# A change to a kernel

A Trainium2 kernel in raw Bass. Each change is traced through the code before it is run; then its result is given, and at the end why.

## The inputs

The reference program's inputs, by name, type and shape:

~~~text
L0_attn_query: float32 [1, 1024, 256]
L0_attn_kv_k: float32 [32, 128, 256]
L0_attn_kv_v: float32 [32, 128, 256]
L0_attn_Wq: float32 [256, 256]
L0_attn_Wo: float32 [256, 256]
L0_ffn_router_w: float32 [8, 256]
L0_ffn_w1: float32 [8, 256, 64]
L0_ffn_w2: float32 [8, 64, 256]
L0_ffn_w3: float32 [8, 256, 64]
L0_c: float32 [1, 256]
L0_wmod: float32 [256, 1536]
L1_attn_key: float32 [2, 256, 256]
L1_attn_value: float32 [2, 256, 256]
L1_attn_Wqkv: float32 [768, 256]
L1_attn_Wproj: float32 [256, 256]
L1_attn_bproj: float32 [256]
L1_ffn_ln1_w: float32 [256]
L1_ffn_ln2_w: float32 [256]
L1_ffn_wq: float32 [256, 2048]
L1_ffn_wk: float32 [256, 2048]
L1_ffn_wv: float32 [256, 2048]
L1_ffn_wo: float32 [2048, 256]
L1_ffn_gate_w: float32 [16, 256]
L1_ffn_eg_w: float32 [16, 176, 256]
L1_ffn_eu_w: float32 [16, 176, 256]
L1_ffn_ed_w: float32 [16, 256, 176]
L1_ffn_sg_w: float32 [352, 256]
L1_ffn_su_w: float32 [352, 256]
L1_ffn_sd_w: float32 [256, 352]
L1_c: float32 [1, 256]
L1_wmod: float32 [256, 1536]
~~~

## The kernel

This version passes the check below. Parts that the changes do not touch are left out, as marked.

~~~python
from contextlib import ExitStack
import numpy as np
import concourse.bass as bass
from concourse import mybir
F32 = mybir.dt.float32
BF16 = mybir.dt.bfloat16
F32R = mybir.dt.float32r
ALU = mybir.AluOpType
ACT = mybir.ActivationFunctionType
AX = mybir.AxisListType
P = 128
T = 1024
TT = T // P
D = 256
DC = D // P
H = 16
HD = 16
QH = 512
STRIP = 64
MROWS = 3
LOW_K, MROW = 32, 48
SROWS = MROW + MROWS
QMAX_ROWS = STRIP + SROWS
class Room:
    def __init__(self, nc, ctx, tag, cleared):
        self.nc, self.ctx, self.tag, self.cleared, self.sems = nc, ctx, tag, cleared, []
        ctx.callback(self.end)
    def end(self):
        for s in self.cleared:
            self.nc.release_semaphore(s)
        numbers = [s.num for s in self.sems]
        self.nc.clear_and_free_semaphores(self.sems)
        self.cleared[:] = [self.nc.alloc_semaphore(name=f"{self.tag}_held{n}", num=n) for n in numbers]
    def sb(self, name, shape, dt=F32):
        return self.ctx.enter_context(self.nc.sbuf_tensor(f"{self.tag}_{name}", shape, dt))
    def sem(self, name):
        self.sems.append(self.nc.alloc_semaphore(name=f"{self.tag}_{name}"))
        return self.sems[-1]
    def block(self):
        return self.ctx.enter_context(self.nc.Block())
CLEARED = []
def send_rows(eng, strips, rows, sources, h, per_strip, loaded):
    at = HD * (h % 8)
    for n in strips:
        cols = slice(0, T) if per_strip is None else slice(n * per_strip, (n + 1) * per_strip)
        for m, src in enumerate(sources):
            row = STRIP * n + HD * m
            eng.dma_start(rows[row:row + HD, :].bitcast(F32), src[at:at + HD, h // 8, cols].bitcast(F32)).then_inc(loaded, 16)
# ... lines 49 to 54 stand in the diff
        self.psum, self.ident, self.o_dram, self.den_dram, self.w_dram = psum, ident, o_dram, den_dram, w_dram
        self.o_stored, self.o_full, self.o_out, self.s1_free, self.chunks = o_stored, o_full, o_out, s1_free, chunks
        self.o, self.gate, self.x, self.bias_dram = o, gate, x, bias_dram
        sb, sem = room.sb, room.sem
        self.o4 = sb("o4", [P, DC, 4, T])
        self.w = sb("w", [P, DC, D])
        self.w_direct = sb("w_direct", [P, 2, D + 1])
        self.den4 = sb("den4", [P, 2, 4, P])
        self.den = sb("den", [P, 2, P])
        self.rec = sb("rec", [P, 2, P])
        self.rec_wide = sb("rec_wide", [P, T])
        self.rec_token = sb("rec_token", [P, self.STEPS])
        self.bias = sb("bias", [P, D]) if bias_dram is not None else None
        parts = range(len(self.PARTS))
        self.den_loaded, self.sums_loaded, self.den_steps, self.sum_steps = (
            [sem(f"{n}{i}") for i in parts] for n in ("den_loaded", "sums_loaded", "den_steps", "sum_steps"))
        self.rec_ready, self.rec_stored, self.wide_loaded, self.o_ready = (
            [sem(f"{n}{i}") for i in parts] for n in ("rec_ready", "rec_stored", "wide_loaded", "o_ready"))
        self.w_clear, self.w_loaded, self.w_gated, self.sel_ready = sem("w_clear"), sem("w_loaded"), sem("w_gated"), sem("sel_ready")
        self.out_full, self.out_free, self.token_ready = sem("out_full"), sem("out_free"), sem("token_ready")
        self.bias_loaded, self.bias_scaled, self.bias_done = (
            (sem(n) for n in ("bias_loaded", "bias_scaled", "bias_done")) if bias_dram is not None else (None, None, None))
    def rows(self, n):
        lo, hi, c = self.PARTS[n]
        return slice(0, HD * (hi - lo))
# ... lines 80 to 89 stand in the diff
        sp.dma_start(self.w_direct[32 * g:32 * g + HD, :, 0:D],
                     self.w_dram[HD * DIRECT[0]:HD * H, :].rearrange("(h d) n -> d h n", d=HD)).then_inc(self.w_loaded, 16)
    def store_reciprocals(self, sp, n):
        lo, hi, c = self.PARTS[n]
# ... lines 94 to 122 stand in the diff
            first = self.den4[rows, n, 0, :] if g == 1 else self.den[rows, n, :]
            pool.tensor_tensor(self.den[rows, n, :], first, self.den4[rows, n, g, :], ALU.add).then_inc(self.den_steps[n], 1)
        pool.wait_ge(self.den_steps[n], 3)
    def add_sums(self, pool, n, strips):
        rows, c = self.rows(n), self.PARTS[n][2]
        pool.wait_ge(self.sums_loaded[n], 64 * (1 + n))
        for g in strips:
            if g > 1:
                pool.wait_ge(self.sum_steps[n], g - 1)
            first = self.o4[rows, c, 0, :] if g == 1 else self.o[rows, c, :]
            pool.tensor_tensor(self.o[rows, c, :], first, self.o4[rows, c, g, :], ALU.add).then_inc(self.sum_steps[n], 1)
# ... lines 134 to 140 stand in the diff
        pool.memset(self.w_direct[:, :, 0:D], 0.0).then_inc(self.w_clear, 1)
# ... lines 142 to 148 stand in the diff
    def scale_bias(self, pool):
        pool.wait_ge(self.bias_loaded, 16)
        pool.tensor_tensor(self.bias[:, :], self.bias[:, :], self.gate, ALU.mult).then_inc(self.bias_scaled, 1)
        pool.wait_ge(self.bias_scaled, 1)
    def add_bias(self, pool, i):
        pool.tensor_tensor(self.x[:, 4 * i:4 * i + 4, :], self.x[:, 4 * i:4 * i + 4, :],
                           self.bias[:, :].unsqueeze(1).broadcast_to([P, 4, D]), ALU.add).then_inc(self.bias_done, 1)
        pool.wait_ge(self.bias_done, i + 1)
    def select(self, dve):
        by_strip = self.ident[:, :].rearrange("p (g r) -> p r g", r=32)
        for n in range(2):
            dve.tensor_reduce(self.w_direct[:, n, D:D + 1], by_strip[:, HD:HD + 1, :], AX.X, ALU.add).then_inc(self.sel_ready, 1)
    def reciprocals(self, dve, n):
        rows = self.den_rows(n)
        dve.wait_ge(self.den_steps[n], 3)
        dve.reciprocal(self.rec[rows, n, :], self.den[rows, n, :]).then_inc(self.rec_ready[n], 1)
    def is_pair(self, k):
        return self.PAIRS <= k < self.PAIRS + 4
    def tile_of(self, k):
        return k if k < 8 else k - 8 if k < self.PAIRS else k - self.PAIRS
    def add_out(self, dve, k):
        bank = k % 4
        dve.wait_ge(self.out_full, k + 1)
        if k == 0 and self.bias is not None:
            dve.wait_ge(self.bias_done, 2)
        if self.is_pair(k):
            i = k - self.PAIRS
            dve.wait_ge(self.out_free, 8 + 2 * i + 2 if i < 2 else 2 * i + 2)
            dve.tensor_tensor(self.x[:, 2 * i:2 * i + 2, :], self.x[:, 2 * i:2 * i + 2, :],
                              self.psum[:, bank, :].rearrange("p (a n) -> p a n", n=D), ALU.add).then_inc(self.out_free, 1)
            return
        t = self.tile_of(k)
        dve.reciprocal(self.rec_token[:, k:k + 1], self.psum[:, bank, D:D + 1]).then_inc(self.token_ready, 1)
        dve.wait_ge(self.token_ready, k + 1 - (4 if k >= self.PAIRS else 0))
        if k >= 8:
            dve.wait_ge(self.out_free, t + 1 if k < self.PAIRS else self.PAIRS + t // 2 + 1)
        dve.scalar_tensor_tensor(self.x[:, t, :], self.psum[:, bank, 0:D], self.rec_token[:, k:k + 1], self.x[:, t, :],
                                 ALU.mult, ALU.add).then_inc(self.out_free, 1)
    def product(self, pe, k):
        bank = k % 4
        if k == 0:
            pe.wait_ge(self.s1_free, self.chunks)
            pe.wait_ge(self.w_gated, 2)
            pe.wait_ge(self.sel_ready, 2)
        if k >= 4:
            pe.wait_ge(self.out_free, k - 3)
        if self.is_pair(k):
# ... lines 196 to 199 left out
            deep = self.rows(1)
            for a in range(2):
                token, out = slice((2 * i + a) * P, (2 * i + a + 1) * P), self.psum[:, bank, a * D:(a + 1) * D]
# ... lines 203 to 207 left out
        pe.wait_ge(self.o_full, 2 * DIRECT[n] + t // 4 + 1)
        pe.matmul(self.psum[:, bank, 0:D + 1], self.o_out[:, 2 * n + t // 4, (t % 4) * P:(t % 4 + 1) * P], self.w_direct[:, n, :],
                  start=True, stop=True).then_inc(self.out_full, 1)
class Attention:
    def __init__(self, nc, ctx, psum, ident, ident_bf, tag, nkt, nb, o_dram, k_dram=None, v_dram=None, v_sb=None):
        self.nc, self.psum, self.ident, self.ident_bf, self.nkt, self.nb = nc, psum, ident, ident_bf, nkt, nb
        self.k_dram, self.v_dram, self.v_sb, self.o_dram = k_dram, v_dram, v_sb, o_dram
# ... lines 215 to 223 left out
        self.us = 2 * H
# ... lines 225 to 228 left out
        if k_dram is not None:
            self.k_in = sb("k_in", [P, self.per_strip], F32)
            self.v_in = sb("v_in", [P, nkt * HD], F32)
        self.k_rows = sb("k_rows", [P, nb, self.per_strip], F32R)
        self.q_rows = sb("q_rows", [P, nb, T], F32R)
        self.v_ext = sb("v_ext", [P, nb, nkt, 32], F32)
        self.probs = sb("probs", [P, self.pring, QH], F32)
        self.o_out = sb("o_out", [P, 4, QH], F32)
        self.max_part = sb("max_part", [P, 2, 4, self.nch], F32)
        self.zeros = sb("zeros", [P, nkt * HD], F32)
# ... lines 239 to 241 left out
        self.q_max = sb("q_max", [P, 2, QH], F32R)
# ... lines 243 to 265 left out
        self.o_stored = [sem(f"o_stored{b}") for b in range(2)]
    def merging(self, den_dram, o, w_dram, gate, x, bias_dram=None):
        return Merge(self.room, self.psum, self.ident, self.o_dram, den_dram, self.o_stored, self.o_full, self.o_out,
                     self.s1_free, self.chunks, o, w_dram, gate, x, bias_dram)
    def out_buffer(self, u):
        return u - 2 * DIRECT[0] if u >= 2 * DIRECT[0] else u % 2
    def steps_after(self, u, g):
        if self.groups >= 8:
            s = (u - 2 * DIRECT[1]) * self.groups + g - 6
# ... lines 275 to 277 left out
        s = (u - 2 * DIRECT[1]) * self.groups + g + 1
# ... lines 279 to 283 left out
    def strip_of(self, j, rows):
        return slice(STRIP * (j % 2), STRIP * (j % 2) + rows)
    def load_k(self, sp, h):
        keys = self.k_dram[HD * h:HD * h + HD, :]
        for n in range(2):
            part = keys[:, n * self.per_strip:(n + 1) * self.per_strip]
            at = STRIP * n
            sp.dma_start(self.k_in[at:at + 2 * HD, :],
                         part.unsqueeze(0).broadcast_to([2, HD, self.per_strip])).then_inc(self.k_loaded, 16)
# ... lines 293 to 295 left out
    def split_keys(self, pool, h):
        b = h % self.nb
        pool.wait_ge(self.k_loaded, 64 * (h + 1))
        pool.tensor_tensor(self.k_rows[:, b, :], self.k_in[:, :], self.zeros[:, 0:1].broadcast_to([P, self.per_strip]),
                           ALU.add).then_inc(self.k_high, 1)
        pool.wait_ge(self.k_high, h + 1)
        for s in range(2):
            low = slice(STRIP * s + LOW_K, STRIP * s + MROW)
# ... lines 304 to 306 left out
    def copy_v(self, pool, h):
        b = h % self.nb
        if self.v_sb is None:
            pool.wait_ge(self.v_loaded, 16 * (h + 1))
            v = self.v_in[:, :].rearrange("p (k d) -> p k d", d=HD)
# ... lines 312 to 315 left out
        z = self.zeros[:, :].rearrange("p (k d) -> p k d", d=HD)
        pool.tensor_tensor(self.v_ext[:, b, :, 0:HD], v, z, ALU.add).then_inc(self.v_ready, 1)
    def clear(self, pool):
# ... lines 319 to 322 left out
        pool.memset(self.v_ext[:, :, :, HD:HD + 1], 1.0).then_inc(self.v_const, 1)
    def prefetch(self, block):
        @block.gpsimd
        def _(pool):
            pool.memset(self.k_in[:, :], 1.0).then_inc(self.k_set, 1)
            pool.wait_ge(self.k_set, 1)
            pool.memset(self.zeros[:, :], 0.0).then_inc(self.zeros_ready, 1)
            pool.wait_ge(self.zeros_ready, 1)
            self.clear(pool)
            self.split_keys(pool, 0)
        @block.sync
        def _(sp):
            sp.wait_ge(self.k_set, 1)
            self.load_k(sp, 0)
            self.load_v(sp, 0)
            sp.wait_ge(self.k_split, 2)
            self.load_k(sp, 1)
    def prepare(self, block):
        @block.gpsimd
        def _(pool):
            pool.memset(self.zeros[:, :], 0.0).then_inc(self.zeros_ready, 1)
            pool.memset(self.k_rows[:, :, :].bitcast(F32), 1.0).then_inc(self.k_set, 1)
            self.clear(pool)
    def run(self, block, load_q, q_loads, merge):
        psum, nkt, nb, steps, groups, group, us = self.psum, self.nkt, self.nb, self.steps, self.groups, self.group, self.us
        q_rows, k_rows = self.q_rows, self.k_rows
        ahead = steps + self.shift
        raw = self.v_sb is None
        first_heads = min(nb, 3)
        in_slots = sum(len(self.steps_after(u, g)) for u in range(us) for g in range(groups))
        def heads_split(u):
            return min(H, self.early + u + 1, nb + u // 2)
        @block.sync
        def _(sp):
            sp.wait_ge(self.q_set, 1)
            if not raw:
                sp.wait_ge(self.k_set, 1)
            for h in range(first_heads):
                load_q(sp, (0,), q_rows[:, h, :], k_rows[:, h, :], h, self.q_loaded[h])
            got = first_heads
            if raw:
                sp.wait_ge(self.v_ready, 1)
                self.load_v(sp, 1)
                for h in range(2, self.early + 1):
                    sp.wait_ge(self.k_split, 2 * h)
                    self.load_k(sp, h)
                    sp.wait_ge(self.v_ready, h)
# ... lines 370 to 378 stand in the diff
                while sent < min(H, heads_split(u) + 1):
                    sp.wait_ge(self.k_split, 2 * sent)
                    self.load_k(sp, sent)
                    sp.wait_ge(self.v_ready, sent)
                    self.load_v(sp, sent)
                    sent += 1
                if u == 2:
                    merge.load_weights(sp)
# ... lines 387 to 404 stand in the diff
        def _(pool):
            def split_max(u):
                n = u % 2
                pool.wait_ge(self.neg_ready, u + 1)
                if u >= 2:
                    pool.wait_ge(self.turned, u - 1)
                bf = self.max_bf[:, n, :, :, :]
                neg = self.neg_max[:, n, :].unsqueeze(2).broadcast_to([P, 4, 2])
                rest = self.max_rest[:, :].unsqueeze(2).broadcast_to([P, 4, 2])
                zero = self.zeros[:, 0:8].rearrange("p (t s) -> p t s", s=2)
                pool.tensor_tensor(bf[:, :, :, MROW], neg, zero, ALU.add).then_inc(self.max_steps, 1)
                pool.wait_ge(self.max_steps, u * 3 + 1)
                pool.tensor_tensor(self.max_rest[:, :], self.neg_max[:, n, :], bf[:, :, 0, MROW], ALU.subtract).then_inc(self.max_steps, 1)
                pool.wait_ge(self.max_steps, u * 3 + 2)
                pool.tensor_tensor(bf[:, :, :, MROW + 1], rest, zero, ALU.add).then_inc(self.max_steps, 1)
                pool.wait_ge(self.max_steps, u * 3 + 3)
                pool.tensor_tensor(bf[:, :, :, MROW + 2], rest, bf[:, :, :, MROW + 1], ALU.subtract).then_inc(self.max_ready, 1)
                pool.wait_ge(self.max_ready, u + 1)
            pool.wait_ge(self.zeros_ready, 1)
            pool.wait_ge(self.v_const, 2)
            pool.wait_ge(self.turn_const, 1)
            merge.clear_weights(pool)
            self.copy_v(pool, 0)
            for h in range(1, self.early):
                if raw:
                    self.split_keys(pool, h)
                self.copy_v(pool, h)
            done = self.early
            split_max(0)
            for u in range(us):
                if u + 1 < us:
                    split_max(u + 1)
                for h in range(done, heads_split(u)):
                    self.copy_v(pool, h)
                    if raw:
                        self.split_keys(pool, h)
                done = heads_split(u)
                if u == 6 and merge.bias is not None:
                    merge.scale_bias(pool)
                if u in (8, 9) and merge.bias is not None:
# ... lines 445 to 455 stand in the diff
            merge.add_sums(pool, 1, (1, 2, 3))
            merge.scale(pool, 1)
        @block.tensor
        def _(pe):
            def first_wait(n):
                u, c = n // steps, n % steps
                if n >= 2:
                    pe.wait_ge(self.s1_free, n - 1)
                if c == 0 and u % 2 == 0:
                    h = u // 2
                    pe.wait_ge(self.q_loaded[h % nb], 16 * q_loads * (h // nb + 1))
                    if raw:
                        pe.wait_ge(self.k_split, 2 * h + 2)
            def first_half(n, s):
                u, c = n // steps, n % steps
                b, half, qt, ch = (u // 2) % nb, u % 2, c // self.nch, c % self.nch
                q0, k0 = half * QH + qt * P, ch * 512
                rows = self.strip_of(s, MROW)
                return pe.matmul(psum[:, 2 * (n % 2) + s, :], q_rows[rows, b, q0:q0 + P], k_rows[rows, b, k0:k0 + 512],
                                 start=True, stop=True)
            def bank_free(u, n):
                if n < self.ring:
                    u, n = u - 1, n + nkt + 1
                if u < 0:
                    return
                if n - self.ring == self.turn_at:
                    if u + 1 < us:
                        pe.wait_ge(self.row_ready, u + 2)
                else:
                    j = n - self.ring - (n - self.ring > self.turn_at)
                    pe.wait_ge(self.exp_done, u * nkt + j + 1)
            def turn_maxima(u):
                b, half, bank = (u // 2) % nb, u % 2, self.bank_of(self.turn_at)
                bank_free(u - 1, self.turn_at)
                if u == 0:
                    pe.wait_ge(self.turn_const, 2)
                pe.matmul(psum[0:QMAX_ROWS, bank, :], self.ident_r[0:STRIP + MROW, 0:QMAX_ROWS],
                          q_rows[0:STRIP + MROW, b, half * QH:(half + 1) * QH], start=True, stop=False)
                pe.wait_ge(self.max_ready, u + 1)
                for t in range(4):
                    parts = self.max_bf[:, u % 2, t, :, :].rearrange("p s r -> p (s r)")
                    mm = pe.matmul(psum[0:QMAX_ROWS, bank, t * P:(t + 1) * P], parts[:, 0:QMAX_ROWS], self.ident_bf[:, :], start=False, stop=(t == 3))
                mm.then_inc(self.turned, 1)
            def pv_group(u, n):
                b = (u // 2) % nb
                pe.wait_ge(self.exp_done, u * nkt + group * (n + 1))
                if n == 0:
# ... lines 503 to 514 left out
            def second_chunk(u, j):
                b, k0, rows = (u // 2) % nb, (j // 2) * P, self.strip_of(j, SROWS)
                pe.matmul(psum[:, self.bank_of(self.filling(j)), :], k_rows[rows, b, k0:k0 + P],
                          self.q_max[rows, u % 2, :], start=True, stop=True).then_inc(self.s2_full, 1)
# ... lines 519 to 541 left out
                elif u > 0:
                    pv_group(u - 1, groups - 1)
            for n in range(ahead):
                first_wait(n)
                first_half(n, 0)
                first_half(n, 1).then_inc(self.s1_full, 1)
            turn_maxima(0)
            for u in range(us):
                for g in range(groups):
                    slot(u, g)
                    for k in self.steps_after(u, g):
                        merge.product(pe, k)
            pv_group(us - 1, groups - 1)
            for k in range(in_slots, merge.STEPS):
                merge.product(pe, k)
        @block.vector
        def _(dve):
            def first_pass_chunk(n):
                u, c = n // steps, n % steps
                dve.wait_ge(self.s1_full, n + 1)
                dve.tensor_reduce(self.max_part[:, u % 2, c // self.nch, c % self.nch:c % self.nch + 1],
                                  psum[:, 2 * (n % 2):2 * (n % 2) + 2, :], AX.XY, ALU.max).then_inc(self.s1_free, 1)
                if c == steps - 1:
                    dve.wait_ge(self.s1_free, n + 1)
                    if u >= 2:
                        dve.wait_ge(self.max_ready, u - 1)
                    dve.tensor_reduce(self.neg_max[:, u % 2, :], self.max_part[:, u % 2, :, :], AX.X, ALU.max,
                                      negate=True).then_inc(self.neg_ready, 1)
            def take_sums(u):
                half = u % 2
                dve.wait_ge(self.pv_done, (u + 1) * groups)
                if 2 <= u < 2 * DIRECT[1]:
                    dve.wait_ge(self.o_stored[half], 16 * (u // 2))
                dve.tensor_copy(self.o_out[:, self.out_buffer(u), :], psum[:, 7, :]).then_inc(self.o_full, 1)
            dve.tensor_copy(self.ident_r[:, :], self.ident[:, :]).then_inc(self.turn_const, 1)
            merge.select(dve)
            for n in range(ahead):
                first_pass_chunk(n)
            for u in range(us):
                for s in range(steps):
                    if s == 2 and u > 0:
                        take_sums(u - 1)
                        if u == 2 * DIRECT[1]:
                            merge.reciprocals(dve, 1)
                    n = u * steps + s + ahead
                    if n < self.chunks:
                        first_pass_chunk(n)
# ... lines 589 to 595 stand in the diff
                merge.add_out(dve, k)
            dve.wait_ge(merge.out_free, merge.STEPS)
        @block.scalar
        def _(act):
            def put_row(u):
                act.wait_ge(self.turned, u + 1)
                act.activation(self.q_max[0:QMAX_ROWS, u % 2, :], psum[0:QMAX_ROWS, self.bank_of(self.turn_at), :],
                               ACT.Copy).then_inc(self.row_ready, 1)
            act.wait_ge(self.q_set, 1)
            if not raw:
                act.wait_ge(self.k_set, 1)
            for h in range(first_heads):
                load_q(act, (1,), q_rows[:, h, :], k_rows[:, h, :], h, self.q_loaded[h])
            put_row(0)
            for u in range(us):
                for j in range(nkt):
                    p = u * nkt + j
                    if j == self.turn_at and u + 1 < us:
                        put_row(u + 1)
                    act.wait_ge(self.s2_full, p + 1)
                    if p >= self.pring and p % group == 0:
                        act.wait_ge(self.pv_done, (p - self.pring) // group + 1)
                    act.activation(self.probs[:, p % self.pring, :], psum[:, self.bank_of(self.filling(j)), :],
                                   ACT.Exp).then_inc(self.exp_done, 1)
LN_EPS = 1e-5
RMS_EPS = 1e-6
def setup(nc, psum, c_dram, wmod_dram, ident_dram, ident, ident_bf, mod_col, mod_row, gates, x_dram, x, extra_dram, extra, attention, space):
    with ExitStack() as ctx:
        r = Room(nc, ctx, "setup", CLEARED)
        c_sb = r.sb("c", [P, 2 * DC])
        wmod = space[:, :, :, :].rearrange("p c g t -> p (c g t)")[:, 0:24 * D].rearrange("p (l c n) -> p l c n", l=2, c=DC)
        c_loaded, x_loaded, id_loaded = r.sem("c_loaded"), r.sem("x_loaded"), r.sem("id_loaded")
        w_loaded = [r.sem(f"w_loaded{i}") for i in range(2)]
        block = r.block()
        @block.sync
        def _(sp):
            sp.dma_start(c_sb[:, :], c_dram).then_inc(c_loaded, 16)
            sp.dma_start(ident[:, :], ident_dram).then_inc(id_loaded, 16)
            for n in range(2):
                sp.dma_start(wmod[:, n, :, :], wmod_dram[n].rearrange("(c p) n -> p c n", p=P)).then_inc(w_loaded[n], 16)
            sp.dma_start(x[:, :, :], x_dram.rearrange("(t p) d -> p t d", p=P)).then_inc(x_loaded, 16)
            sp.dma_start(extra, extra_dram).then_inc(x_loaded, 16)
        modulation(r, block, psum, c_sb, c_loaded, wmod, w_loaded, ident, id_loaded, ident_bf, mod_col, mod_row, gates)
        attention.prefetch(block)
        @block.scalar
        def _(act):
            act.wait_ge(x_loaded, 32)
# ... lines 643 to 647 left out
def modulation(r, block, psum, c_sb, c_loaded, wmod, w_loaded, ident, id_loaded, ident_bf, mod_col, mod_row, gates):
    cols = [(0, 0), (0, 1), (0, 3), (0, 4), (1, 0), (1, 1)]
    rows = [(0, 2), (0, 5), (1, 2), (1, 5), (1, 3), (1, 4)]
# ... lines 651 to 705 left out
    def _(pe):
        pe.wait_ge(silu_steps, 3)
        pe.wait_ge(wide_ready, 4)
        for l in range(2):
            pe.wait_ge(w_loaded[l], 16)
# ... lines 711 to 720 left out
            for i, (layer, v) in enumerate(rows):
# ... lines 722 to 817 left out
def project(nc, psum, tag, h_t, w, names, highs, lows, v_sb=None, attention=None):
    with ExitStack() as ctx:
# ... lines 820 to 844 left out
        def _(act):
# ... lines 846 to 849 left out
            if v_sb is not None:
                for t in range(TT):
                    act.wait_ge(v_full, t + 1)
                    act.activation(v_sb[:, :, t, :], psum[:, t % 4, 0:D].rearrange("p (h d) -> p h d", d=HD),
                                   ACT.Copy).then_inc(v_taken, 1)
        @block.vector
        def _(dve):
            for n, (i, c, half) in enumerate(pieces):
                cut = slice(half * 512, (half + 1) * 512)
# ... lines 859 to 862 left out
def route(nc, psum, tag, h_t, w, ident, n_exp, top, n_rows, cw_dram):
    with ExitStack() as ctx:
# ... lines 865 to 871 left out
        cw_t = r.sb("cw_t", [P, T])
# ... lines 873 to 896 left out
        def _(dve):
# ... lines 898 to 905 left out
            for e_at in range(n_exp):
                for lo, hi, op in ((0, e_at, ALU.is_ge), (e_at, n_exp, ALU.is_gt)):
                    if lo < hi:
                        dve.tensor_tensor(above[:, :, e_at, lo:hi], s[:, :, lo:hi], s[:, :, e_at:e_at + 1].broadcast_to([P, TT, hi - lo]),
# ... lines 910 to 914 left out
            dve.tensor_tensor(s[:, :, :], s[:, :, :], best[:, :].unsqueeze(2).broadcast_to([P, TT, n_exp]),
# ... lines 916 to 921 left out
            dve.tensor_tensor(e[:, :, :], e[:, :, :], total[:, :].unsqueeze(2).broadcast_to([P, TT, n_exp]),
# ... lines 923 to 927 left out
def experts_low(nc, psum, h_bf, w_in, w2_in, cw_dram, gate, x):
    ff, hid = 64, 512
    mt = hid // P
    with ExitStack() as ctx:
# ... lines 932 to 935 left out
        cw = r.sb("cw", [P, mt, T])
# ... lines 937 to 940 left out
        hid_w = r.sb("hid_w", [P, mt, T])
        hid_parts = r.sb("hid_parts", [P, 2, mt, T], F32R)
# ... lines 943 to 950 left out
        def _(sp):
            for m in range(mt):
                for j in range(P // ff):
                    e = m * (P // ff) + j
                    sp.dma_start(cw[ff * j:ff * j + ff, m, :], cw_dram[e:e + 1, :].broadcast_to([ff, T])).then_inc(cw_loaded, 16)
# ... lines 956 to 977 left out
        def _(act):
            def high(n):
                m, half = pieces[n]
                cut = slice(half * 512, (half + 1) * 512)
# ... lines 982 to 996 left out
        def _(pool):
            for n, (m, half) in enumerate(pieces):
                cut = slice(half * 512, (half + 1) * 512)
# ... lines 1000 to 1019 left out
def add_gated(dve, psum, bank, y_full, add, add_done, gate, x, x_done):
    for i in range(TT // 2):
# ... lines 1022 to 1024 left out
        dve.tensor_tensor(add[:, i % 2, :].rearrange("p (a n) -> p a n", n=D),
                          psum[:, bank + i, :].rearrange("p (a n) -> p a n", n=D),
                          gate.unsqueeze(1).broadcast_to([P, 2, D]), ALU.mult).then_inc(add_done, 1)
# ... lines 1028 to 1032 left out
EXPERTS, TOP, HIDDEN = 16, 6, 176
# ... lines 1034 to 1036 left out
PARTS = [(0, 0), (0, 1), (1, 0)]
FF_SCALE = 1.0 / float(np.sqrt(np.float32(FD)))
def wide_attention(nc, psum, t_t, qk_in, wv_in, wo_in, qk_dram, wv_dram, wo_dram, mask_dram, ident, x2):
    plan = {0: ("q", 0, 1), 1: ("k", 0, 1), 2: ("k", 1, 0), 3: ("v", 0, 0), 4: ("v", 0, 1), 5: ("q", 1, 0), 6: ("v", 0, 2),
            7: ("v", 0, 3), 8: ("q", 1, 1), 9: ("k", 1, 1), 11: ("q", 2, 0), 13: ("k", 2, 0)}
    order = {piece: n for n, piece in enumerate(plan.values())}
# ... lines 1043 to 1048 left out
    with ExitStack() as ctx:
        r = Room(nc, ctx, "wide", CLEARED)
        t_parts = r.sb("t_parts", [P, 2, DC, T], F32R)
# ... lines 1052 to 1054 left out
        q_t = r.sb("q_t", [P, 2, 2, T], F32R)
        k_t = r.sb("k_t", [P, 2, 2, T], F32R)
        v = r.sb("v", [P, 2, TT, 2, FD], F32R)
        probs = r.sb("probs", [P, 2, T])
# ... lines 1059 to 1090 left out
        def piece_in(p, n):
            piece = plan.get(p % (2 * slots))
            if piece is None:
                return None
            r, h = p // (2 * slots), 2 * (p // (2 * slots)) + piece[1]
            return (ahead + r * pieces + order[piece], piece[0], h, piece[2]) if h * slots < n else None
# ... lines 1097 to 1134 left out
        def _(pool):
            def split(it, n, each, parts, par, src, size, loaded, hi, lo, used=None):
# ... lines 1137 to 1140 left out
                pool.tensor_tensor(parts[:, par, 0, :], src[:, :], zero[:, :].broadcast_to([P, size]), ALU.add).then_inc(hi, 1)
                pool.wait_ge(hi, it * each + (n + 1))
                pool.tensor_tensor(parts[:, par, 1, :], src[:, :], parts[:, par, 0, :], ALU.subtract).then_inc(lo, 1)
# ... lines 1144 to 1166 left out
        def _(pe):
            def product(out, left, right, first, last):
                for n, (a, b) in enumerate(PARTS):
                    mm = pe.matmul(out, left(a), right(b), start=(first and n == 0), stop=(last and n == len(PARTS) - 1))
                return mm
            def project(it, count, what, h, part, bank=6):
# ... lines 1173 to 1178 left out
                for k in range(DC):
                    if what != "v":
                        cut, at = slice(part * 512, (part + 1) * 512), ("qk".index(what) * DC + k) * FD
# ... lines 1182 to 1189 left out
            def scores(it, h, i):
# ... lines 1191 to 1196 left out
                for lo in range(0, n, 512):
                    hi = min(lo + 512, n)
                    product(s[:, lo:hi], lambda a: q_t[:, par, a, i * P:(i + 1) * P], lambda b: k_t[:, par, b, lo:hi], True, hi < n)
# ... lines 1200 to 1209 left out
            def times_v(it, h, half):
# ... lines 1211 to 1216 left out
                for j in range(n):
                    lo = max(0, (j - 4 * half) * P)
                    mm = product(psum[:, 7, lo:512], lambda a: v[:, a, j, par, :], lambda b: p_t[half][:, b, j, lo:512], j == 0, j == n - 1)
# ... lines 1220 to 1232 left out
            def slot(it, p, n):
                tile, piece, past, use = tile_of(p, n), piece_in(p, n), tile_of(p - 2, n), bank7(p, n)
# ... lines 1235 to 1238 left out
                if piece:
                    project(it, *piece)
# ... lines 1241 to 1260 left out
        def _(act):
# ... lines 1262 to 1269 left out
            def slot(it, p, n):
                tile, piece, past, use = tile_of(p - 1, n), piece_in(p - 1, n), tile_of(p - 3, n), bank7(p - 1, n)
                if piece:
                    take_projection(it, *piece)
# ... lines 1274 to 1283 left out
            for half in range(2):
                for c in range(DC):
                    cut = slice(half * 512, (half + 1) * 512)
# ... lines 1287 to 1291 left out
        def _(dve):
# ... lines 1293 to 1305 left out
            def invert(it, h, half):
                dve.wait_ge(exp_done, it * (2 * slots) + (slots * h + 4 * (half + 1)))
                cut = slice(4 * half, 4 * (half + 1))
# ... lines 1309 to 1313 left out
            def slot(it, p, n):
                tile, piece, past, use = tile_of(p - 1, n), piece_in(p - 1, n), tile_of(p - 3, n), bank7(p - 1, n)
# ... lines 1316 to 1320 left out
                if piece:
                    take_projection(it, *piece)
# ... lines 1323 to 1330 left out
            for half in range(2):
                for c in range(DC):
                    cut = slice(half * 512, (half + 1) * 512)
# ... lines 1334 to 1342 left out
def experts_high(nc, psum, t_t, gu_in, dn_in, gu_dram, down_dram, cw_dram, ident, x2, gate, x, out_dram):
# ... lines 1344 to 1347 left out
    with ExitStack() as ctx:
        r = Room(nc, ctx, "high", CLEARED)
        t_parts = r.sb("t_parts", [P, 2, DC, T], F32R)
        gu = r.sb("gu", [P, 2, 2, 2 * DC * P], F32R)
        dn = r.sb("dn", [P, 2, 2, D], F32R)
        cw = r.sb("cw", [P, 2, T])
# ... lines 1354 to 1357 left out
        y_t = r.sb("y_t", [P, DC, T])
        gated = r.sb("gated", [P, 2, 2 * D])
        w_loaded = [r.sem(f"w_loaded{i}") for i in range(2)]
# ... lines 1361 to 1376 left out
        def _(sp):
            for n in range(UT):
# ... lines 1379 to 1381 left out
                if n >= 1:
                    sp.dma_start(gu_in[:, par, :], gu_dram[n]).then_inc(w_loaded[par], 16)
                    sp.dma_start(dn_in[:, par, :], down_dram[n]).then_inc(w_loaded[par], 16)
                if n >= 2:
                    sp.wait_ge(hid_done, 2 * n - 2)
                first = min(n * P // HIDDEN, EXPERTS + 1)
                cut = min((first + 1) * HIDDEN - n * P, P) if first < EXPERTS + 1 else P
                parts = [(0, cut, first), (cut, P, first + 1)] if cut < P else [(0, P // 2, first), (P // 2, P, first)]
                for lo, hi, e in parts:
                    sp.dma_start(cw[lo:hi, par, :], cw_dram[e:e + 1, :].broadcast_to([hi - lo, T])).then_inc(cw_loaded[par], 16)
# ... lines 1392 to 1397 left out
        def _(pe):
            def down(it, k):
# ... lines 1400 to 1403 left out
                for c in range(DC):
                    for n, (a, b) in enumerate(PARTS):
                        mm = pe.matmul(psum[:, 4 + 2 * c + half, :], dn[:, par, a, c * P:(c + 1) * P], hid_parts[:, k % 4, b, :],
                                       start=(k < 2 and n == 0), stop=(k >= n_pos - 2 and n == len(PARTS) - 1))
                mm.then_inc(down_done, 1)
            def position(it, k):
# ... lines 1410 to 1417 left out
                for i in range(2):
                    for c in range(DC):
                        for n, (a, b) in enumerate(PARTS):
                            at = (i * DC + c) * P
                            mm = pe.matmul(psum[:, 2 * (k % 2) + i, :], gu[:, par, a, at:at + P],
                                           t_parts[:, b, c, half * 512:(half + 1) * 512],
                                           start=(c == 0 and n == 0), stop=(c == DC - 1 and n == len(PARTS) - 1))
# ... lines 1425 to 1438 left out
        def _(act):
            def split_gu(it, n):
                if n >= 1:
                    act.wait_ge(w_loaded[n % 2], it * 32 + 32 * ((n + 1) // 2))
# ... lines 1443 to 1472 left out
        def _(pool):
# ... lines 1474 to 1483 left out
            pool.tensor_tensor(x2[:, :, :], x2[:, :, :], gate.unsqueeze(1).broadcast_to([P, TT, D]), ALU.mult).then_inc(x2_added, 1)
# ... lines 1485 to 1487 left out
        def _(dve):
# ... lines 1489 to 1498 left out
            for half in range(2):
                for c in range(DC):
                    dve.wait_ge(t_hi, DC * half + c + 1)
                    cut = slice(half * 512, (half + 1) * 512)
# ... lines 1503 to 1505 left out
            for i in range(TT // 2):
                g = gated[:, i % 2, :].rearrange("p (a n) -> p a n", n=D)
                dve.wait_ge(y_turned, 2 * i + 2)
                dve.tensor_tensor(g, psum[:, i, :].rearrange("p (a n) -> p a n", n=D),
                                  gate.unsqueeze(1).broadcast_to([P, 2, D]), ALU.mult).then_inc(gated_done, 1)
                dve.wait_ge(gated_done, i + 1)
                dve.tensor_tensor(x[:, 2 * i:2 * i + 2, :], x[:, 2 * i:2 * i + 2, :], g, ALU.add).then_inc(x_done, 1)
def adaln_two_layers(nc, i, out):
    CLEARED.clear()
    with ExitStack() as ctx:
# ... lines 1516 to 1521 left out
        h_t = sb("h_t", [P, DC, T])
# ... lines 1523 to 1528 left out
        o0 = scratch("o0", [H, P, T])
        o1 = scratch("o1", [H, P, T])
        den0 = scratch("den0", [H, T])
        den1 = scratch("den1", [H, T])
        cw0 = scratch("cw0", [8, T])
        cw1 = scratch("cw1", [EXPERTS + 2, T])
# ... lines 1535 to 1537 left out
        with ExitStack() as part:
            with ExitStack() as core:
                attention = Attention(nc, core, psum, ident, ident_bf, "a0", nk0 // P, 3, o0, i["k0"], i["v0"])
                q_high = core.enter_context(nc.sbuf_tensor("q_high", [P, DC, T], F32R))
                q_low = core.enter_context(nc.sbuf_tensor("q_low", [P, DC, T], F32R))
                def load_q(eng, strips, q_rows, k_rows, h, loaded):
                    send_rows(eng, strips, q_rows, (q_high, q_low, q_high), h, None, loaded)
                merge = attention.merging(den0, h_t, i["wo0"], gates[:, 0, :], x)
                with ExitStack() as front:
                    setup(nc, psum, i["c"], i["wmod"], i["ident"], ident, ident_bf, mod_col, mod_row, gates, i["x"], x,
                          i["ln_w"], ln_w[:, :], attention, merge.o4)
# ... lines 1549 to 1552 left out
                with nc.Block() as block:
                    attention.run(block, load_q, 6, merge)
        with ExitStack() as part:
            h_bf = part.enter_context(nc.sbuf_tensor("h_bf", [P, DC, T], BF16))
# ... lines 1557 to 1565 left out
        with ExitStack() as part:
            with ExitStack() as core:
                v_sb = core.enter_context(nc.sbuf_tensor("v_sb", [P, H, TT, HD], F32))
                attention = Attention(nc, core, psum, ident, ident_bf, "a1", T // P, 4, o1, v_sb=v_sb)
                q_high, q_low, k_high, k_low = (core.enter_context(nc.sbuf_tensor(f"{n}1", [P, DC, T], F32R))
                                                for n in ("q_high", "q_low", "k_high", "k_low"))
                def load_q(eng, strips, q_rows, k_rows, h, loaded):
                    send_rows(eng, strips, q_rows, (q_high, q_low, q_high), h, None, loaded)
                    send_rows(eng, strips, k_rows, (k_high, k_high, k_low), h, T // 2, loaded)
                merge = attention.merging(den1, h_t, i["wproj1"], gates[:, 2, :], x, i["bproj"])
# ... lines 1576 to 1580 left out
                with nc.Block() as block:
                    attention.run(block, load_q, 12, merge)
# ... lines 1583 to 1597 left out
def laid_out(a):
    def turned(w):
        return w.T
# ... lines 1601 to 1611 left out
    qkv = a["L1_attn_Wqkv"].reshape(H, 3, HD, D).transpose(3, 1, 0, 2).reshape(D, 3 * D)
    order = np.arange(P)
    out = {
        "x": a["L0_attn_query"].reshape(T, D),
        "c": np.concatenate([a["L0_c"].reshape(DC, P).T, a["L1_c"].reshape(DC, P).T], 1),
# ... lines 1617 to 1620 left out
        "v0": a["L0_attn_kv_v"].reshape(-1, P, H, HD).transpose(2, 1, 0, 3).reshape(H, P, -1),
# ... lines 1622 to 1626 left out
        "ln_w": np.concatenate([a["L1_ffn_ln1_w"].reshape(DC, P).T, a["L1_ffn_ln2_w"].reshape(DC, P).T], 1),
# ... lines 1628 to 1632 left out
def kernel(**inputs):
# ... lines 1634 to 1639 left out
    out = nc.dram_tensor("out", (T, D), F32, kind="ExternalOutput").ap()
    adaln_two_layers(nc, aps, out)
    r = run_bass_kernel_spmd(nc, [{f"in_{k}": v for k, v in arrays.items()}], core_ids=[0])
    return r.results[0]["out"].reshape(1, T, D)
~~~

## The check

Each version is built for the chip and then run in the instruction-level simulator with its race detector on. The run must end, and the outputs must be finite and agree with the reference within bounds. A version can fail by a data race, a semaphore race, a deadlock, NaN or inf, wrong values, a read of memory that it has not written, or a refusal by the build. The simulator fills memory that was never written with NaN and refuses most reads of bytes that still belong to an earlier tile.

## Change 1, to the kernel above

~~~diff
--- before.py
+++ after.py
@@ -49,6 +49,7 @@
 DIRECT = (H - 2, H - 1)
 class Merge:
     PARTS = ((0, 8, 0), (8, DIRECT[0], 1))
+    PIECES = ((0, 8), (8, 12), (12, DIRECT[0]))
     STEPS = 20
     PAIRS = 12
     def __init__(self, room, psum, ident, o_dram, den_dram, o_stored, o_full, o_out, s1_free, chunks, o, w_dram, gate, x, bias_dram=None):
@@ -80,10 +81,22 @@
     def den_rows(self, n):
         lo, hi, c = self.PARTS[n]
         return slice(0, 8 * (hi - lo))
+    def place(self, lo, hi):
+        n = 0 if lo < self.PARTS[0][1] else 1
+        first = self.PARTS[n][0]
+        return n, self.PARTS[n][2], slice(HD * (lo - first), HD * (hi - first)), slice(8 * (lo - first), 8 * (hi - first))
+    def piece_dram(self, lo, hi):
+        return self.o_dram[lo:hi, :, :].rearrange("h p t -> (h p t)").rearrange("(p h t) -> p h t", p=P, t=T)
     def load_weights(self, sp):
-        sp.dma_start(self.w[:, :, :], self.w_dram.rearrange("(c p) n -> p c n", p=P)).then_inc(self.w_loaded, 16)
+        for lo, hi in self.PIECES + ((DIRECT[0], H),):
+            n, c, rows, den_rows = self.place(lo, hi)
+            sp.dma_start(self.w[rows, c, :], self.w_dram[HD * lo:HD * hi, :].rearrange("(h d) n -> d h n", d=HD)).then_inc(self.w_loaded, 16)
         if self.bias is not None:
             sp.dma_start(self.bias[:, :], self.bias_dram.broadcast_to([P, D])).then_inc(self.bias_loaded, 16)
+    def store(self, sp, u):
+        h, half = u // 2, u % 2
+        lo, hi = next(piece for piece in self.PIECES if piece[0] <= h < piece[1])
+        sp.dma_start(self.piece_dram(lo, hi)[:, h - lo, half * QH:(half + 1) * QH], self.o_out[:, half, :]).then_inc(self.o_stored[half], 16)
     def load_direct(self, sp, g):
         if g == 0:
             sp.wait_ge(self.w_clear, 1)
@@ -94,29 +107,28 @@
         sp.wait_ge(self.rec_ready[n], 1)
         sp.dma_start(self.den_dram[lo:hi, :].rearrange("h (c n) -> (h c) n", n=P), self.rec[self.den_rows(n), n, :]).then_inc(self.rec_stored[n], 16)
     def widen(self, sp, n):
-        lo, hi, c = self.PARTS[n]
         sp.wait_ge(self.rec_stored[n], 16)
         if n > 0:
             sp.wait_ge(self.o_ready[n - 1], 1)
-        sp.dma_start(self.rec_wide[self.rows(n), :],
-                     self.den_dram[lo:hi, :].unsqueeze(1).broadcast_to([hi - lo, HD, T])).then_inc(self.wide_loaded[n], 16)
-    def load_den(self, sp, n, lo, hi):
-        first = self.PARTS[n][0]
+        for lo, hi in self.PIECES:
+            if self.place(lo, hi)[0] == n:
+                rows = self.place(lo, hi)[2]
+                sp.dma_start(self.rec_wide[rows, :], self.den_dram[lo:hi, :].unsqueeze(0).broadcast_to([HD, hi - lo, T])).then_inc(self.wide_loaded[n], 16)
+    def load_den(self, sp, lo, hi):
+        n, c, rows, den_rows = self.place(lo, hi)
         for stored in self.o_stored:
             sp.wait_ge(stored, 16 * hi)
-        for g in range(4):
-            sp.dma_start(self.den4[8 * (lo - first):8 * (hi - first), n, g, :],
-                         self.o_dram[lo:hi, 32 * g + HD, :].rearrange("h (c n) -> h c n", n=P)).then_inc(self.den_loaded[n], 16)
-    def load_sums(self, sp, n, lo, hi, strips):
-        first, c = self.PARTS[n][0], self.PARTS[n][2]
+        by_row = self.piece_dram(lo, hi).rearrange("(g r) h (c n) -> r (h c) g n", r=32, n=P)
+        sp.dma_start(self.den4[den_rows, n, :, :], by_row[HD]).then_inc(self.den_loaded[n], 16)
+    def load_sums(self, sp, lo, hi, strips):
+        n, c, rows, den_rows = self.place(lo, hi)
         for stored in self.o_stored:
             sp.wait_ge(stored, 16 * hi)
         for g in strips:
-            sp.dma_start(self.o4[HD * (lo - first):HD * (hi - first), c, g, :],
-                         self.o_dram[lo:hi, 32 * g:32 * g + HD, :]).then_inc(self.sums_loaded[n], 16)
+            sp.dma_start(self.o4[rows, c, g, :], self.piece_dram(lo, hi)[32 * g:32 * g + HD, :, :].rearrange("d h t -> (d h) t")).then_inc(self.sums_loaded[n], 16)
     def add_den(self, pool, n):
         rows = self.den_rows(n)
-        pool.wait_ge(self.den_loaded[n], 64 * (1 + n))
+        pool.wait_ge(self.den_loaded[n], 16 * (1 + n))
         for g in (1, 2, 3):
             if g > 1:
                 pool.wait_ge(self.den_steps[n], g - 1)
@@ -134,7 +146,7 @@
         pool.wait_ge(self.sum_steps[n], strips[-1])
     def scale(self, pool, n):
         rows, c = self.rows(n), self.PARTS[n][2]
-        pool.wait_ge(self.wide_loaded[n], 16)
+        pool.wait_ge(self.wide_loaded[n], 16 * (1 + n))
         pool.tensor_tensor(self.o[rows, c, :], self.o[rows, c, :], self.rec_wide[rows, :], ALU.mult).then_inc(self.o_ready[n], 1)
         pool.wait_ge(self.o_ready[n], 1)
     def clear_weights(self, pool):
@@ -142,7 +154,7 @@
         pool.wait_ge(self.w_clear, 1)
     def gate_weights(self, pool):
         gate = self.gate.unsqueeze(1).broadcast_to([P, 2, D])
-        pool.wait_ge(self.w_loaded, 80)
+        pool.wait_ge(self.w_loaded, 128)
         pool.tensor_tensor(self.w[:, :, :], self.w[:, :, :], gate, ALU.mult).then_inc(self.w_gated, 1)
         pool.tensor_tensor(self.w_direct[:, :, 0:D], self.w_direct[:, :, 0:D], gate, ALU.mult).then_inc(self.w_gated, 1)
         pool.wait_ge(self.w_gated, 2)
@@ -370,9 +382,8 @@
                     self.load_v(sp, h)
             sent = self.early + 1 if raw else H
             for u in range(2 * DIRECT[0]):
-                h, half = u // 2, u % 2
                 sp.wait_ge(self.o_full, u + 1)
-                sp.dma_start(self.o_dram[h, :, half * QH:(half + 1) * QH], self.o_out[:, half, :]).then_inc(self.o_stored[half], 16)
+                merge.store(sp, u)
                 if got < min(H, nb + (u + 1) // 2):
                     load_q(sp, (0, 1), q_rows[:, got % nb, :], k_rows[:, got % nb, :], got, self.q_loaded[got % nb])
                     got += 1
@@ -387,18 +398,18 @@
                 if 2 <= u < 6:
                     merge.load_direct(sp, u - 2)
                 if u == 16:
-                    merge.load_den(sp, 0, 0, 8)
-                if u in (18, 20):
-                    merge.load_sums(sp, 0, 0, 8, range(u - 18, u - 16))
-                if u == 23:
+                    merge.load_den(sp, 0, 8)
+                if 16 <= u < 20:
+                    merge.load_sums(sp, 0, 8, (u - 16,))
+                if u == 21:
                     merge.store_reciprocals(sp, 0)
+                if u == 22:
+                    merge.widen(sp, 0)
                 if u == 24:
-                    merge.widen(sp, 0)
-                    merge.load_den(sp, 1, 8, 12)
-                if u == 25:
-                    merge.load_sums(sp, 1, 8, 12, range(4))
-            merge.load_den(sp, 1, 12, 14)
-            merge.load_sums(sp, 1, 12, 14, range(4))
+                    merge.load_den(sp, 8, 12)
+                    merge.load_sums(sp, 8, 12, range(4))
+            merge.load_den(sp, 12, 14)
+            merge.load_sums(sp, 12, 14, range(4))
             merge.store_reciprocals(sp, 1)
             merge.widen(sp, 1)
         @block.gpsimd
@@ -445,11 +456,11 @@
                     merge.add_bias(pool, u - 8)
                 if u == 11:
                     merge.gate_weights(pool)
-                if u == 21:
+                if u == 19:
                     merge.add_den(pool, 0)
-                if 22 <= u < 25:
-                    merge.add_sums(pool, 0, (u - 21,))
-                if u == 26:
+                if 21 <= u < 24:
+                    merge.add_sums(pool, 0, (u - 20,))
+                if u == 25:
                     merge.scale(pool, 0)
                 if u == 29:
                     merge.add_den(pool, 1)
@@ -589,7 +600,7 @@
                     if s % 2 == 1:
                         for k in self.steps_after(u, s // 2):
                             merge.add_out(dve, k)
-                if u == 22:
+                if u == 20:
                     merge.reciprocals(dve, 0)
             take_sums(us - 1)
             for k in range(in_slots, merge.STEPS):
~~~

### Trace

**1. Hunks in order.**
- `PIECES = ((0, 8), (8, 12), (12, 14))` is added to `Merge`.
- `place` and `piece_dram` are new. `load_weights` becomes four DMAs into `w`. `store` is new and writes `o_dram` through the `piece_dram` view.
- `widen` loads `rec_wide` piece by piece. `load_den` becomes one DMA per piece into `den4`. `load_sums` reads the new view into `o4`.
- Waits: `den_loaded` becomes 16*(1+n), `wide_loaded` becomes 16*(1+n), `w_loaded` becomes 128.
- The sync loop calls `merge.store`. The sums, reciprocal store and widen steps move to u = 16..19 (and 24 for heads 8..11), 21 and 22.
- Pool steps move to 19, 21..23 and 25. The DVE `reciprocals(dve, 0)` call moves from u 22 to u 20.

**2. `place`.** (0,8) gives n=0, c=0, rows 0:128, den rows 0:64. (8,12) gives n=1, c=1, rows 0:64, den rows 0:32. (12,14) gives rows 64:96, den rows 32:48. (14,16) gives rows 96:128, den rows 48:64. The four cover `w` c=0 and c=1 on all partitions, so `gate_weights`, which multiplies `self.w[:, :, :]`, meets no unwritten byte. `rows(1)` is 0:96 and `den_rows(1)` is 0:48, which are the unions of their pieces.

**3. DRAM view.** `o_dram[lo:hi]` is one contiguous block of nh*128*1024 floats. It is flattened and recut as p (stride nh*1024), h (stride 1024), t. `store` writes `[:, h - lo, half]`, which is [128, 512], from `o_out[:, half, :]`, also [128, 512]. For u=0, 9 and 27 the targets are head 0 half 0, head 4 half 1 of piece (0,8), and head 13 half 1 of piece (12,14). Every element of a piece is written exactly once over its heads and halves. Pieces do not overlap in DRAM.

**4. Is the row order the same in all operands?** For a piece, the sums are `"d h t -> (d h) t"`, so row = nh*d + h. The merge is legal because d has stride nh*1024 and h has stride 1024. Weights use `"(h d) n -> d h n"`, the same order. `rec_wide` takes `unsqueeze(0).broadcast_to([HD, hi - lo, T])`, again d outer and h inner. The contraction over partitions pairs equal (d, h) in `o` and `w`, and each row is scaled by its own head's reciprocal. The order is consistent in all three. Direct heads keep `w_direct`, with its own untouched layout.

**5. Denominators.** `"(g r) h (c n) -> r (h c) g n"` with r=32 has h stride 1024 and c stride 128 with eight c values, so (h c) merges to stride 128. `by_row[HD]` takes partitions 32g+16, the rows the old slice `32 * g + HD` took. Its shape is [8*nh, 4, 128], and `den4[den_rows, n, :, :]` has the same shape. Row 8*h + c matches `store_reciprocals`, which writes `"h (c n) -> (h c) n"` with heads lo..hi of the part in order. For part 1, rows 0:32 are heads 8..11 and 32:48 are heads 12..13, which agrees.

**6. Are the DMA operands legal?** The `w` destination is [128, 256] against a [16, 8, 256] source. The destination steps partitions in dim 0 only, so the warning in the Trainium skill's DMA page about a non-leading dim that steps partitions does not apply to it. The removed `rec_wide` load had the same kind of pair, [128, T] from [8, 16, T], so the builder accepts unequal ranks of equal count for this kind of pair. The last dims are contiguous. Descriptor counts are in the hundreds at most, far under 65,535 per engine.

**7. Counts.** `w_loaded`: four loads in `load_weights` give 64, four `load_direct` calls give 64, total 128. `den_loaded[0]` gets 16 and `den_loaded[1]` gets 32. `sums_loaded[0]` gets four times 16 = 64 (u 16..19), and `sums_loaded[1]` gets 2*4*16 = 128, against the wait `64 * (1 + n)`. `wide_loaded[0]` is 16 and `wide_loaded[1]` is 32. Every wait asks for the full total, so no partial mixture of DMAs can satisfy one early.

**8. Can `o_stored` pass early?** At sync u=16 the store for head 8, half 0 has been issued before `load_den(sp, 0, 8)` waits for 128 on both. The ninth increment could fill in for an earlier one. However, DVE `take_sums(16)` waits `o_stored[0]` at 16*8 = 128 before it raises `o_full`, which the sync engine needs for that store. At u=17 the same holds for `o_stored[1]`. At u=24 the wait is 192, and `take_sums(24)` has waited 192 on half 0; half 1 has only twelve stores issued. The final wait of 224 is the full count. The order holds. The in-flight store at u=16 goes to piece (8,12), and at u=24 to (12,14), disjoint from what is read.

**9. Does the moved chain deadlock?** Sync at u needs `o_full` u+1, raised in DVE iteration u+1 at s=2.
- Pool u=19 `add_den` needs the sync u=16 load, so DVE u=17. Before it, sync u=16 waits `k_split` for head 10 at most (heads_split(16)+1 = 12, assuming `early` is no limit), which pool finishes by u=16.
- DVE end of u=20 needs `den_steps[0]` at 3, from pool u=19. Pool's `split_max(20)` needs `neg_ready` 21. Since `ahead` is at least `steps` if `shift` is not negative, the chunks of u=20 are reduced by DVE before its u=20 ends.
- Pool u=21 needs the sync u=19 load, which needs DVE u=20 at s=2, ahead of the reciprocal wait.
- Sync u=18 waits head 11 split, pool u=18. Sync u=20 waits head 12, pool u=20. Sync u=22 waits head 13, pool u=22. None needs a pool step that waits on that same sync step.
- Sync u=21 waits `rec_ready[0]`, from DVE u=20. Sync u=22 widens, and pool u=25 consumes it. Sync u=24 waits head 14, pool u=24, which precedes pool u=25.
No cycle results. The lines that set `early` and `shift` are left out.

**10. Buffer reuse.** `rec_wide` is rewritten by `widen(sp, 1)` only after `o_ready[0]`, raised by `scale(0)` on completion. `o4` and `den4` have separate c or n slices for the parts, so the u=24 loads cannot touch what pool is reading for part 0. Within part 1, the two pieces take disjoint rows. `o4` also served `setup` as `space`; that block ends before `run`.

**11. Pool arithmetic.** `add_sums(pool, 0, (u - 20,))` gives strips 1, 2, 3 at u=21, 22, 23, so `sum_steps` reaches 3 before `scale` at u=25. `o` is written one trip earlier than before. The target `h_t` has no printed reader in the run block other than pool's own `add_sums` and `scale` and the products, and the first steps in `steps_after` count from 2*DIRECT[1] = 30. The wait of `product` on `o_ready` is among the left-out lines, unchanged.

**12. Weighing.** Nothing found fails. The riskiest new access is the re-laid `o_dram` read at u=16, beside an in-flight store that shares its semaphore. It is closed by `dve.wait_ge(self.o_stored[half], 16 * (u // 2))` and by the pieces being disjoint. What remains is the builder's handling of the rearranged views, whose strides do merge. The forecast is a pass.

Verdict before the run: it passes the check (chance of passing: 87 in 100).

### Result

The version passed the check.

## Why change 1 passed

A near version read memory that it had not written, or went out of bounds:

~~~text
RuntimeError: Attempt to read data for sbuf tensor a0_w (id: 31) accessed memory that's partially uninitialized
~~~

From that version to this one:

~~~diff
--- before.py
+++ after.py
@@ -89,5 +89,5 @@
         return self.o_dram[lo:hi, :, :].rearrange("h p t -> (h p t)").rearrange("(p h t) -> p h t", p=P, t=T)
     def load_weights(self, sp):
-        for lo, hi in self.PIECES:
+        for lo, hi in self.PIECES + ((DIRECT[0], H),):
             n, c, rows, den_rows = self.place(lo, hi)
             sp.dma_start(self.w[rows, c, :], self.w_dram[HD * lo:HD * hi, :].rearrange("(h d) n -> d h n", d=HD)).then_inc(self.w_loaded, 16)
@@ -155,5 +155,5 @@
     def gate_weights(self, pool):
         gate = self.gate.unsqueeze(1).broadcast_to([P, 2, D])
-        pool.wait_ge(self.w_loaded, 112)
+        pool.wait_ge(self.w_loaded, 128)
         pool.tensor_tensor(self.w[:, :, :], self.w[:, :, :], gate, ALU.mult).then_inc(self.w_gated, 1)
         pool.tensor_tensor(self.w_direct[:, :, 0:D], self.w_direct[:, :, 0:D], gate, ALU.mult).then_inc(self.w_gated, 1)
~~~

The easiest break is in `w`. `gate_weights` multiplies all of `self.w[:, :, :]`, while `load_weights` now fills it piece by piece. `PIECES` ends at `DIRECT[0]` = 14. Its pieces fill chunk 0 on all 128 partitions, then rows 0:64 and 64:96 of chunk 1. The extra `((DIRECT[0], H),)` places heads 14 and 15 at rows 96:128 of chunk 1, so every row is written.

The near version looped over `self.PIECES` alone and waited for 112 (3 × 16 plus 64 from `load_direct`). Rows 96:128 of chunk 1 had no writer, and the message names `a0_w` as partially uninitialized. The reader is likely the `self.w` multiply in `gate_weights`, since the message names no instruction. The fourth DMA makes the total 64 + 64 = 128, the value now waited for. The rule comes from the message and the check: no read of unwritten bytes by an elementwise instruction such as this multiply.

The layout also holds. Sums, weights and widened reciprocals all put d outside h. `o_dram` is written and read through the same `piece_dram`. The wait for 16 × `hi` is not filled early, because `take_sums` waits `self.o_stored[half], 16 * (u // 2)` before it raises the `o_full` that sync needs.

On a chip. No chip run of this version is shown, and a pass in the simulator leaves that open.

The trace in hindsight. The forecast was right. Step 2 decided it: it found the four pieces cover all of `w`, exactly what the near version lacked, and step 7 recounted 128. Steps 4, 5 and 8 close the row order and the early-wait risk from printed lines. 

Step 6 inferred from the removed `rec_wide` load that the builder takes operands of unequal rank; the pass settles that for these views in the build. Step 9 assumed `early` and `shift`, though `early + u + 1` cannot be the minimum at u=16 for any non-negative `early`; the pass settles the deadlock doubt. Step 11 rested on the left-out `product` lines for who waits on `o_ready`; the run reports no race there.

To carry over. When one whole-buffer load is split into pieces, add up the partitions and chunks the pieces cover, compare them with the widest later read of the buffer, and recount the semaphore total that read waits for.
